# Linear-attention block with layer normalization and a router-selected expert FFN

A Trainium2 kernel in raw Bass for eight cores, and a series of changes to it. Each change is traced through the code, then its result is given.

The first phase normalizes `x`, projects keys and values for 16 groups of 512 rows, and sums `exp` key features times values into `ctxacc`. The second runs 148 slots on PE and 149 on SP, ACT and DVE: PE projects queries and forms `num`, DVE divides in `att`, SP transposes into `attT`, PE applies `proj`, DVE adds the residual, and DVE, or ACT for the tiles in `Y_ACT`, normalizes into `y`. The sum of `y` picks one expert, whose weights Pool loads, and `f1` and `f2` run the FFN in tiles of 256 or 512 rows through `P1`, `P2` and the ring `hb`. Each engine has its own program, SBUF regions are reused at fixed offsets between phases, and only the explicit semaphore waits order one engine against another.

## The inputs

The reference program's inputs, by name, type and shape, before any split over the cores:

~~~text
L0_attn_x: float32 [8, 8192, 1024]
L0_attn_Wq: float32 [1024, 1024]
L0_attn_bq: float32 [1024]
L0_attn_Wk: float32 [1024, 1024]
L0_attn_bk: float32 [1024]
L0_attn_Wv: float32 [1024, 1024]
L0_attn_bv: float32 [1024]
L0_attn_Wproj: float32 [1024, 1024]
L0_attn_bproj: float32 [1024]
L0_attn_wq_feat: float32 [64, 256]
L0_attn_wk_feat: float32 [64, 256]
L0_ffn_Wr: float32 [1024, 8]
L0_ffn_br: float32 [8]
L0_ffn_W1: float32 [8, 1024, 4096]
L0_ffn_b1: float32 [8, 4096]
L0_ffn_W2: float32 [8, 4096, 1024]
L0_ffn_b2: float32 [8, 1024]
~~~

## The kernel

This version passes the check below.

~~~python
import contextlib
import numpy as np
import ml_dtypes
import concourse.bass as bass
import concourse.mybir as mybir
from concourse.bass_utils import run_bass_kernel_spmd
F32 = mybir.dt.float32
BF16 = mybir.dt.bfloat16
I32 = mybir.dt.int32
AF = mybir.ActivationFunctionType
ALU = mybir.AluOpType
AXX = mybir.AxisListType.X
N_CORES = 8
SEQ = 8192
D = 1024
H = 16
FD = 256
DFF = 4096
NEXP = 8
TG = 512
NG = SEQ // TG
NSUB = SEQ // 128
NU = 8 * NG
TC = 256
NCT = SEQ // TC
LAG_Q = 7
LAG_N = 2
LAG_P = 12
RING = 4
NSLOT = NU + LAG_P + 8
Y_ACT = range(52, 63)
KB = 1024
SMALL0 = 16512
MAIN0 = 20352
MAIN_END = MAIN0 + 204 * KB
W1_BLOCKS = [(0, 1), (1, 2), (2, 3), (3, 4), (4, 6), (6, 8),
             (8, 12), (12, 16), (16, 24), (24, 32)]
W2_BLOCKS = [(0, 8), (8, 18), (18, 25), (25, 32)]
TILES = [(0, 1), (2,)] + [(h, h + 1) for h in range(3, NCT - 1, 2)] + [(NCT - 1,)]
F1_ORDER = [(t, fc) for f0, f1e in W1_BLOCKS for t in range(2) for fc in range(f0, f1e)]
F1_ORDER += [(t, fc) for t in range(2, len(TILES)) for fc in range(32)]
F1_POS = {tf: i for i, tf in enumerate(F1_ORDER)}
F1_DONE = [max(F1_POS[(t, fc)] for fc in range(32)) + 1 for t in range(len(TILES))]
TILE_OF = {h: t for t, hs in enumerate(TILES) for h in hs}
def build_program():
    nc = bass.Bass("TRN2", target_bir_lowering=False)
    x_d = nc.dram_tensor("x", [SEQ, D], F32, kind="ExternalInput")
    wq_d = nc.dram_tensor("wq", [2, 128, 8, 512], F32, kind="ExternalInput")
    wk_d = nc.dram_tensor("wk", [2, 128, 8, 512], F32, kind="ExternalInput")
    wv_d = nc.dram_tensor("wv", [2, 128, 8, 512], F32, kind="ExternalInput")
    wp_d = nc.dram_tensor("wp", [2, 128, 8, 512], F32, kind="ExternalInput")
    bc_d = nc.dram_tensor("bcols", [128, 16], F32, kind="ExternalInput")
    bvr_d = nc.dram_tensor("bvrep", [128, D], F32, kind="ExternalInput")
    bpr_d = nc.dram_tensor("bprep", [128, D], F32, kind="ExternalInput")
    wqf_d = nc.dram_tensor("wqf", [128, FD], F32, kind="ExternalInput")
    wkf_d = nc.dram_tensor("wkf", [128, FD], F32, kind="ExternalInput")
    wr_d = nc.dram_tensor("wr", [128, 512], F32, kind="ExternalInput")
    rc_d = nc.dram_tensor("rconst", [128, 24], F32, kind="ExternalInput")
    w1_d = nc.dram_tensor("w1", [NEXP * 32, 128, D], F32, kind="ExternalInput")
    b1_d = nc.dram_tensor("b1", [NEXP * 32, 128], F32, kind="ExternalInput")
    w2_d = nc.dram_tensor("w2", [NEXP * DFF, D], F32, kind="ExternalInput")
    b2_d = nc.dram_tensor("b2", [NEXP * 32, 32], F32, kind="ExternalInput")
    eye_d = nc.dram_tensor("eyebf", [128, 128], BF16, kind="ExternalInput")
    out_d = nc.dram_tensor("out", [SEQ, D], F32, kind="ExternalOutput")
    x1_scr = nc.dram_tensor("x1scr", [SEQ, D], F32, kind="Internal")
    xn_scr = nc.dram_tensor("xnscr", [NG, 128, 8, TG], BF16, kind="Internal")
    y_scr = nc.dram_tensor("yscr", [SEQ, D], BF16, kind="Internal")
    ctx = contextlib.ExitStack()
    def at(name, shape, dt, off):
        return nc.alloc_sbuf_tensor_at(name, shape, dt, offset=off)
    small_at = [SMALL0]
    def small(name, shape, dt):
        n = 4 * int(np.prod(shape[1:]))
        t = at(name, shape, dt, small_at[0])
        small_at[0] += (n + 31) // 32 * 32
        assert small_at[0] <= MAIN0
        return t
    def main(name, shape, dt, kb):
        return at(name, shape, dt, MAIN0 + int(kb * KB))
    def sem(name):
        return ctx.enter_context(nc.semaphore(name))
    epscol = small("epscol", [128, 1], F32)
    seq128 = small("seq128", [128, 128], F32)
    part = small("part", [128, 1], F32)
    self32 = small("self32", [128, 136], F32)
    selb = small("selb", [128, 136], BF16)
    dsm = small("dsm", [128, 8], F32)
    rec = small("rec", [128, 8], F32)
    rc = small("rconst_s", [128, 24], F32)
    cand = small("cand", [128, 8], F32)
    smax = small("smax", [128, 1], F32)
    eseli = small("eseli", [128, 1], I32)
    b1selT = small("b1selT", [128, 32], F32)
    bcols = small("bcols_s", [128, 16], F32)
    bkc, bqc = bcols[:, 0:8], bcols[:, 8:16]
    warm = small("warm", [128, 1], F32)
    bst = small("bst", [128, 48], F32)
    mv = [small(f"mv{i}", [128, 8], F32) for i in range(2)]
    lnv = [small(f"lnv{i}", [128, 4], F32) for i in range(2)]
    rstd = [small(f"rstd{i}", [128, 4], F32) for i in range(2)]
    bsty = small("bsty", [128, 48], F32)
    mvy = small("mvy", [128, 8], F32)
    lnvy = small("lnvy", [128, 4], F32)
    rstdy = small("rstdy", [128, 4], F32)
    nmy = small("nmy", [128, 4], F32)
    nmry = small("nmry", [128, 4], F32)
    wk = main("wk_s", [128, 2, 8, 512], BF16, 0)
    wv = main("wv_s", [128, 2, 8, 512], BF16, 16)
    wq = main("wq_s", [128, 2, 8, 512], BF16, 32)
    wp = main("wp_s", [128, 2, 8, 512], BF16, 48)
    xnT = [main(f"xnT{i}", [128, 8, TG], BF16, 64 + 8 * i) for i in range(2)]
    kT = main("kT", [128, 8, TG], BF16, 80)
    v = [main(f"v{i}", [128, 4, H, 65], BF16, 88 + 8.125 * i) for i in range(2)]
    kp = [main(f"kp{i}", [128, 2, 1024], BF16, 104.25 + 4 * i) for i in range(2)]
    ctxacc = main("ctxacc", [128, 32, 65], F32, 112.25)
    xa = [main(f"xa{i}", [128, D], F32, 128.25 + 4 * i) for i in range(8)]
    xn = [main(f"xn{i}", [128, 4, D], BF16, 160.25 + 8 * i) for i in range(2)]
    bvrep = main("bvrep_s", [128, D], F32, 176.25)
    attk = [main(f"attk{i}", [128, 4, D], BF16, 8 * i) for i in range(2)]
    yacc = main("yacc", [128, D], F32, 122)
    attT = [main(f"attT{i}", [128, 8, TG], BF16, 16 + 8 * i) for i in range(2)]
    qT = main("qT", [128, 8, TG], BF16, 80)
    xb = [main(f"xb{i}", [128, D], F32, 88 + 4 * i) for i in range(8)]
    wr = main("wr_s", [128, 512], F32, 120)
    qp = [main(f"qp{i}", [128, 2048], BF16, 128.25 + 4 * i) for i in range(RING)]
    y = [main(f"y{i}", [128, D], BF16, 172.25 + 2 * i) for i in range(8)]
    b0 = 188.25
    eye = main("eye", [128, 128], BF16, b0)
    wqf = main("wqf_s", [128, FD], BF16, b0 + 0.25)
    wkf = main("wkf_s", [128, FD], BF16, b0 + 0.75)
    ctxT = main("ctxT", [128, 32, 65], BF16, b0 + 1.25)
    bprep = main("bprep_s", [128, D], F32, b0 + 7.25)
    dsb = main("dsb", [128, TG], F32, b0 + 11.25)
    w1 = main("w1_s", [128, 32, 8, 128], BF16, 0)
    yta = main("yta", [128, 8, 2 * TC], BF16, 64)
    ytb = main("ytb", [128, 8, TC], BF16, 72)
    x1c = [main(f"x1c{i}", [128, D], F32, 76 + 4 * i) for i in range(3)]
    b2rep = main("b2rep", [128, D], F32, 88)
    w2a = main("w2a", [128, 18, D], BF16, 92)
    w2b = main("w2b", [128, 14, D], BF16, 176)
    w2 = [w2a[:, i, :] for i in range(18)] + [w2b[:, i, :] for i in range(14)]
    hb = [main(f"hb{i}", [128, 32, TC], BF16, 128 + 16 * i) for i in range(3)]
    PF = [ctx.enter_context(nc.psum_tensor(f"pf{i}", [128, 1024], F32)) for i in range(2)]
    PK = ctx.enter_context(nc.psum_tensor("pk", [128, 512], F32))
    PV = ctx.enter_context(nc.psum_tensor("pv", [128, 512], F32))
    PN = ctx.enter_context(nc.psum_tensor("pn", [128, 1024], F32))
    PC, PT = PN[:, 0:512], PN[:, 512:1024]
    W_ALT = NU - LAG_P - LAG_Q + 1
    PTb = [b.bitcast(BF16) for b in (PT, PC, PF[1][:, 0:512], PF[1][:, 512:1024])]
    PNv = PN[:, :].rearrange("p (b c) -> p b c", c=512)[:, :, 0:260
                                                        ].rearrange("p b (k d) -> p b k d", d=65)
    PKV = [PK[:, :], PV[:, :]]
    P1 = [PF[0][:, 0:512], PF[0][:, 512:1024], PF[1][:, 0:512], PF[1][:, 512:1024]]
    P2 = [PK[:, :], PV[:, :], PC, PT]
    s_eye = sem("s_eye")
    s_bc = sem("s_bcols")
    s_bv = sem("s_bv")
    s_const = sem("s_const")
    s_wkf = sem("s_wkf")
    s_wqf = sem("s_wqf")
    s_wk = [sem(f"s_wk{i}") for i in range(2)]
    s_wv = [sem(f"s_wv{i}") for i in range(2)]
    s_wq = sem("s_wq")
    s_wp = sem("s_wp")
    s_ms = sem("s_memset")
    s_d = sem("s_dve_chain")
    s_xa = [sem(f"s_xa{i}") for i in range(8)]
    s_va = sem("s_va")
    s_ln = sem("s_ln")
    s_rstd = sem("s_rstd")
    s_aff = sem("s_aff")
    s_tp = sem("s_tp")
    s_tev = sem("s_tev")
    s_xtr = [sem(f"s_xtr{i}") for i in range(2)]
    s_xst = [sem(f"s_xst{i}") for i in range(2)]
    s_kmm = sem("s_kmm")
    s_kev = sem("s_kev")
    s_vmm = sem("s_vmm")
    s_vev = sem("s_vev")
    s_kf = sem("s_kf")
    s_kexp = sem("s_kexp")
    s_ctx = sem("s_ctx")
    s_cev = sem("s_cev")
    s_xnl = [sem(f"s_xnl{i}") for i in range(2)]
    s_qmm = sem("s_qmm")
    s_qev = sem("s_qev")
    s_qf = sem("s_qf")
    s_qexp = sem("s_qexp")
    s_n = sem("s_n")
    s_att = sem("s_att")
    s_atr = [sem(f"s_atr{i}") for i in range(4)]
    s_pr = sem("s_pr")
    s_xb = [sem(f"s_xb{i}") for i in range(8)]
    s_xbp = sem("s_xbp")
    s_x1 = sem("s_x1")
    s_x1st = [sem(f"s_x1st{i}") for i in range(8)]
    s_vy = sem("s_vy")
    s_rstdy = sem("s_rstdy")
    s_yd = sem("s_y_dve")
    s_ya = sem("s_y_act")
    s_nmr = sem("s_nmr")
    s_yacc = sem("s_yacc")
    s_ysm = sem("s_ysm")
    s_wr = sem("s_wr")
    s_yst = [sem(f"s_yst{i}") for i in range(8)]
    s_rdve = sem("s_router_dve")
    s_rpe = sem("s_router_pe")
    s_gb1 = sem("s_gb1")
    s_gb2 = sem("s_gb2")
    s_gw1 = [sem(f"s_gw1_{i}") for i in range(len(W1_BLOCKS))]
    s_gw2 = [sem(f"s_gw2_{i}") for i in range(4)]
    s_yta = sem("s_yta")
    s_ytb = sem("s_ytb")
    s_x1c = [sem(f"s_x1c{i}") for i in range(3)]
    s_f1 = sem("s_f1")
    s_hev = sem("s_hev")
    s_f2 = sem("s_f2")
    s_oc = sem("s_oc")
    s_ost = [sem(f"s_ost{i}") for i in range(3)]
    N_CONST = 2
    def p_bank(w):
        return PK[:, :] if w >= W_ALT and w % 2 == 1 else PV[:, :]
    def wait_y(eng, n):
        if n in Y_ACT:
            eng.wait_ge(s_ya, n - Y_ACT[0] + 1)
        elif n < Y_ACT[0]:
            eng.wait_ge(s_yd, n + 1)
        else:
            eng.wait_ge(s_yd, n + 1 - len(Y_ACT))
    def sp_prog(sp):
        def load_xa(n):
            if n >= 8:
                sp.wait_ge(s_aff, n - 7)
            sp.dma_start(out=xa[n % 8][:, :], in_=x_d[n * 128:(n + 1) * 128, :]
                         ).then_inc(s_xa[n % 8], 16)
        def load_xn(g):
            sp.wait_ge(s_xst[g % 2], 16 * (NG // 2))
            if g < 2:
                sp.wait_ge(s_vmm, 8 * (NG - 1 + g))
            else:
                sp.wait_ge(s_qmm, 8 * (g - 1))
            sp.dma_start(out=xnT[g % 2][:, :, :], in_=xn_scr[g]).then_inc(s_xnl[g % 2], 16)
        sp.dma_start(out=eye[:, :], in_=eye_d[:, :]).then_inc(s_eye, 16)
        for n in range(4):
            load_xa(n)
        sp.dma_start(out=bcols[:, :], in_=bc_d[:, :]).then_inc(s_bc, 16)
        sp.wait_ge(s_wk[0], 16)
        sp.dma_start(out=bvrep[:, :], in_=bvr_d[:, :]).then_inc(s_bv, 16)
        for n in range(4, 8):
            load_xa(n)
        sp.wait_ge(s_wv[1], 16)
        for n in range(8, 16):
            load_xa(n)
        sp.dma_start(out=bprep[:, :], in_=bpr_d[:, :]).then_inc(s_const, 16)
        sp.dma_start(out=rc[:, :], in_=rc_d[:, :]).then_inc(s_const, 16)
        for g in range(NG):
            if 4 <= g + 2 < NG:
                for s in range(4):
                    load_xa(4 * (g + 2) + s)
            if g < 2:
                sp.wait_ge(s_tev, 8 * (g + 1))
            else:
                for s in range(4):
                    sp.wait_ge(s_aff, 4 * g + s + 1)
                    if s == 0:
                        sp.wait_ge(s_kmm, 8 * (g - 1))
                        sp.wait_ge(s_vmm, 8 * (g - 1))
                        sp.wait_ge(s_xst[g % 2], 16 * (g // 2))
                    sp.dma_start_transpose(out=xnT[g % 2][:, :, s * 128:(s + 1) * 128],
                                           in_=xn[g % 2][:, s, :]).then_inc(s_xtr[g % 2], 16)
                sp.wait_ge(s_xtr[g % 2], 64 * (g // 2))
            sp.dma_start(out=xn_scr[g], in_=xnT[g % 2][:, :, :]).then_inc(s_xst[g % 2], 16)
        load_xn(0)
        load_xn(1)
        for u in range(NSLOT + 1):
            if u % 8 == 1 and 2 <= (u + 15) // 8 < NG:
                load_xn((u + 15) // 8)
            if u % 2 == 1 and 0 <= (u - LAG_P + 8) // 2 < NSUB:
                n = (u - LAG_P + 8) // 2
                if n < 8:
                    sp.wait_ge(s_cev, NU)
                    sp.wait_ge(s_qf, 2 * (u - 2))
                else:
                    wait_y(sp, n - 8)
                    sp.wait_ge(s_x1st[n % 8], 16 * (n // 8))
                sp.dma_start(out=xb[n % 8][:, :], in_=x_d[n * 128:(n + 1) * 128, :]
                             ).then_inc(s_xb[n % 8], 16)
            if u >= 10 and (u - 10) % 8 < 4 and (u - 10) // 8 < NG:
                g, s = (u - 10) // 8, (u - 10) % 8
                sp.wait_ge(s_att, 8 * (g + 1))
                if g >= 2:
                    sp.wait_ge(s_pr, 8 * (g - 1))
                sp.dma_start_transpose(out=attT[g % 2][:, :, s * 128:(s + 1) * 128],
                                       in_=attk[g % 2][:, s, :]).then_inc(s_atr[s], 16)
            if u % 2 == 0 and 0 <= (u - LAG_P - 2) // 2 < NSUB:
                n = (u - LAG_P - 2) // 2
                sp.wait_ge(s_x1, 2 * n + 2)
                sp.dma_start(out=x1_scr[n * 128:(n + 1) * 128, :], in_=xb[n % 8][:, :]
                             ).then_inc(s_x1st[n % 8], 16)
            w = u - LAG_P - 6
            if w >= 0 and w % 4 < 2 and w // 4 < NSUB // 2:
                n = 2 * (w // 4) + w % 4
                wait_y(sp, n)
                sp.dma_start(out=y_scr[n * 128:(n + 1) * 128, :], in_=y[n % 8][:, :]
                             ).then_inc(s_yst[n % 8], 16)
            if u == 3:
                sp.wait_ge(s_cev, NU)
                sp.dma_start(out=wr[:, :], in_=wr_d[:, :]).then_inc(s_wr, 16)
            if u in (NU - 9, NU - 8, NU - 1):
                t = (NU - 9, NU - 8, NU - 1).index(u)
                sp.wait_ge(s_qmm, NU if t == 2 else NU - 8)
                load_yt(sp, t, t)
        sp.wait_ge(s_gw1[5], 16)
        for n in range(3):
            load_x1(sp, n)
        for h in range(NCT):
            if h == 0:
                sp.wait_ge(s_f1, F1_DONE[1])
                load_yt(sp, 3, 0)
                load_yt(sp, 4, 1)
                load_yt(sp, NCT - 1, 2)
            elif h % 2 == 0 and h + 4 < NCT:
                sp.wait_ge(s_f1, F1_DONE[TILE_OF[h + 3] - 1])
                load_yt(sp, h + 3, 0)
                load_yt(sp, h + 4, 1)
            for n in (2 * h, 2 * h + 1):
                sp.wait_ge(s_oc, 2 * n + 2)
                sp.dma_start(out=out_d[n * 128:(n + 1) * 128, :], in_=x1c[n % 3][:, :]
                             ).then_inc(s_ost[n % 3], 16)
                if n + 3 < NSUB:
                    sp.wait_ge(s_ost[n % 3], 16 * (n // 3 + 1))
                    load_x1(sp, n + 3)
        for i in range(3):
            sp.wait_ge(s_ost[i], 16 * len(range(i, NSUB, 3)))
    def load_yt(sp, h, i):
        for n in (2 * h, 2 * h + 1):
            sp.wait_ge(s_yst[n % 8], 16 * (n // 8 + 1))
        if i == 2:
            sp.dma_start_transpose(out=ytb[:, :, :], in_=y_scr[h * TC:(h + 1) * TC, :]
                                   ).then_inc(s_ytb, 16)
        else:
            sp.dma_start_transpose(out=yta[:, :, i * TC:(i + 1) * TC],
                                   in_=y_scr[h * TC:(h + 1) * TC, :]).then_inc(s_yta, 16)
    def load_x1(sp, n):
        sp.wait_ge(s_x1st[n % 8], 16 * (n // 8 + 1))
        sp.dma_start(out=x1c[n % 3][:, :], in_=x1_scr[n * 128:(n + 1) * 128, :]
                     ).then_inc(s_x1c[n % 3], 16)
    def act_prog(act):
        n_ln = [0]
        def rstd_of(s_var, n_var, var, ln, out, s_out):
            act.wait_ge(s_var, n_var)
            act.activation(ln, var, AF.Ln, bias=epscol[:, :], scale=1.0).then_inc(s_ln, 1)
            n_ln[0] += 1
            act.wait_ge(s_ln, n_ln[0])
            act.activation(out, ln, AF.Exp, bias=0.0, scale=-0.5).then_inc(s_out, 1)
        def rstd_0(s):
            rstd_of(s_va, s + 1, mv[0][:, 2 * s + 1:2 * s + 2], lnv[0][:, s:s + 1],
                    rstd[0][:, s:s + 1],
                    s_rstd)
        def rstd_a(g):
            rstd_of(s_va, 4 * (g + 1), mv[g % 2][:, 1:8:2], lnv[g % 2][:, 0:4],
                    rstd[g % 2][:, 0:4], s_rstd)
        def rstd_y(j):
            s = 2 * (j % 2)
            rstd_of(s_vy, 2 * (j + 1), mvy[:, 2 * s + 1:2 * s + 4:2], lnvy[:, s:s + 2],
                    rstdy[:, s:s + 2], s_rstdy)
        def rstd_y1(n):
            s = n % 4
            rstd_of(s_vy, n + 1, mvy[:, 2 * s + 1:2 * s + 2], lnvy[:, s:s + 1],
                    rstdy[:, s:s + 1], s_rstdy)
        def apply_y(n):
            s = n % 4
            c = 2 * (n - Y_ACT[0])
            act.activation(nmy[:, s:s + 1], mvy[:, 2 * s:2 * s + 1], AF.Copy, bias=0.0,
                           scale=-1.0).then_inc(s_nmr, 1)
            act.wait_ge(s_rstdy, n // 2 + 1 + n // (NSUB - 1))
            act.wait_ge(s_nmr, c + 1)
            act.activation(nmry[:, s:s + 1], nmy[:, s:s + 1], AF.Identity, bias=0.0,
                           scale=rstdy[:, s:s + 1]).then_inc(s_nmr, 1)
            act.wait_ge(s_nmr, c + 2)
            act.wait_ge(s_yacc, n - 7)
            act.wait_ge(s_yst[n % 8], 16 * (n // 8))
            act.activation(y[n % 8][:, :], xb[n % 8][:, :], AF.Identity,
                           bias=nmry[:, s:s + 1], scale=rstdy[:, s:s + 1]).then_inc(s_ya, 1)
        def t_ev(g, p):
            n, s, half = 8 * g + p, p // 2, p % 2
            act.wait_ge(s_tp, n + 1)
            act.activation(xnT[g][:, 4 * half:4 * half + 4, s * 128:(s + 1) * 128],
                           PTb[n % 4][:, 0:512].rearrange("p (c t) -> p c t", t=128),
                           AF.Copy).then_inc(s_tev, 1)
        def k_ev(g, p):
            act.wait_ge(s_kmm, 8 * g + p + 1)
            act.activation(kT[:, p, :], PKV[p % 2] if g == 0 else PK[:, :], AF.Identity, bias=bkc[:, p:p + 1], scale=1.0
                           ).then_inc(s_kev, 1)
        def k_exp(g, p):
            n = 8 * g + p
            for par in range(2):
                act.wait_ge(s_kf, 2 * n + par + 1)
                if par == 0 and n >= 2:
                    act.wait_ge(s_ctx, n - 1)
                act.activation(kp[p % 2][:, par, :], PF[par][:, :], AF.Exp).then_inc(s_kexp, 1)
        def q_ev(n):
            act.wait_ge(s_qmm, n + 1)
            act.activation(qT[:, n % 8, :], PK[:, :], AF.Identity,
                           bias=bqc[:, n % 8:n % 8 + 1], scale=1.0).then_inc(s_qev, 1)
        def q_exp(u, fc):
            act.wait_ge(s_qf, 2 * u + fc + 1)
            if fc == 0 and u >= RING:
                act.wait_ge(s_n, u - RING + 1)
            act.activation(qp[u % RING][:, fc * 1024:(fc + 1) * 1024], PF[fc][:, :], AF.Exp
                           ).then_inc(s_qexp, 1)
        act.wait_ge(s_ms, 1)
        act.activation(warm[:, :], epscol[:, :], AF.Ln, bias=epscol[:, :], scale=1.0)
        rstd_0(0)
        for s in range(1, 4):
            rstd_0(s)
            t_ev(0, 2 * s - 2)
            t_ev(0, 2 * s - 1)
        t_ev(0, 6)
        t_ev(0, 7)
        act.wait_ge(s_bc, 16)
        for p in range(8):
            k_ev(0, p)
        rstd_a(1)
        for p in range(8):
            t_ev(1, p)
        for g in range(NG):
            for p in range(8):
                if g == 0 and p == 1:
                    rstd_a(2)
                k_exp(g, p)
                if g + 1 < NG:
                    k_ev(g + 1, p)
                elif p >= 1:
                    if p == 1:
                        act.wait_ge(s_const, 16 * N_CONST)
                    q_ev(p - 1)
                if p == 4 and g + 3 < NG:
                    rstd_a(g + 3)
        for u in range(NSLOT + 1):
            if u + LAG_Q < NU:
                q_ev(u + LAG_Q)
            if u < NU:
                q_exp(u, 0)
                q_exp(u, 1)
            w = u - LAG_P - 4
            if w == NU - 4:
                rstd_y1(NSUB - 2)
                apply_y(NSUB - 2)
                rstd_y1(NSUB - 1)
            elif w >= 0 and w % 4 == 0 and w < NU:
                rstd_y(w // 4)
                for n in (w // 2, w // 2 + 1):
                    if n in Y_ACT:
                        apply_y(n)
        act.wait_ge(s_gb1, 16)
        for n, (t, fc) in enumerate(F1_ORDER):
            act.wait_ge(s_f1, n + 1)
            for i, h in enumerate(TILES[t]):
                i_h = act.activation(hb[h % 3][:, fc, :], P1[n % 4][:, i * TC:(i + 1) * TC],
                                     AF.Relu, bias=b1selT[:, fc:fc + 1], scale=1.0)
            i_h.then_inc(s_hev, 1)
    def dve_prog(dve):
        n_d = [0]
        def mark(ins):
            n_d[0] += 1
            ins.then_inc(s_d, 1)
            return n_d[0]
        def stats_a(g, s):
            n = 4 * g + s
            dve.wait_ge(s_xa[n % 8], 16 * (n // 8 + 1))
            b = 12 * s
            dve.bn_stats(bst[:, b:b + 6], xa[n % 8][:, 0:512])
            c = mark(dve.bn_stats(bst[:, b + 6:b + 12], xa[n % 8][:, 512:1024]))
            dve.wait_ge(s_d, c)
            dve.bn_aggr(mv[g % 2][:, 2 * s:2 * s + 2],
                        bst[:, b:b + 12].rearrange("p (a b) -> p a b", b=6)
                        ).then_inc(s_va, 1)
        def apply_a(g, s):
            n = 4 * g + s
            if g == 0:
                dve.wait_ge(s_rstd, s + 1)
            elif s == 0:
                dve.wait_ge(s_rstd, g + 4)
            if g in (2, 3):
                dve.wait_ge(s_tp, 8 * (g - 2) + 2 * s + 2)
            elif g >= 4 and s == 0:
                dve.wait_ge(s_xtr[g % 2], 64 * (g // 2 - 1))
            dve.tensor_scalar(xn[g % 2][:, s, :], xa[n % 8][:, :],
                              mv[g % 2][:, 2 * s:2 * s + 1], rstd[g % 2][:, s:s + 1], ALU.subtract, ALU.mult).then_inc(s_aff, 1)
        def c_acc(g, p):
            src = PC[:, 0:260].rearrange("p (a b) -> p a b", b=65)
            dst = ctxacc[:, 4 * p:4 * p + 4, :]
            dve.wait_ge(s_ctx, 8 * g + p + 1)
            if g == 0:
                dve.tensor_copy(dst, src).then_inc(s_cev, 1)
            else:
                dve.wait_ge(s_cev, 8 * (g - 1) + p + 1)
                if g < NG - 1:
                    dve.tensor_tensor(dst, src, dst, ALU.add).then_inc(s_cev, 1)
                else:
                    dve.tensor_tensor(ctxT[:, 4 * p:4 * p + 4, :], src, dst, ALU.add
                                      ).then_inc(s_cev, 1)
        def v_ev(g, p):
            s, half = p % 4, p // 4
            if g == 0 and p == 0:
                dve.wait_ge(s_bv, 16)
            dve.wait_ge(s_vmm, 8 * g + p + 1)
            dve.tensor_tensor(v[g % 2][:, s, half * 8:half * 8 + 8, 0:64],
                              (PKV[p % 2] if g == 0 else PV[:, :])
                              .rearrange("p (a b) -> p a b", b=64),
                              bvrep[:, half * 512:half * 512 + 512]
                              .rearrange("p (a b) -> p a b", b=64), ALU.add).then_inc(s_vev, 1)
        def att(n):
            g, p = n // 8, n % 8
            dve.wait_ge(s_n, n + 1)
            c = mark(dve.tensor_scalar(dsm[:, :].rearrange("p (b k) -> p b k", k=4),
                                       PNv[:, :, :, 64], 1e-6, None, ALU.add))
            dve.wait_ge(s_d, c)
            c = mark(dve.reciprocal(rec[:, :], dsm[:, :]))
            dve.wait_ge(s_d, c)
            if p == 0 and g >= 2:
                for s in range(4):
                    dve.wait_ge(s_atr[s], 16 * (g - 1))
            dve.tensor_tensor(attk[g % 2][:, :, p * 128:(p + 1) * 128]
                              .rearrange("p s (b d) -> p b s d", d=64),
                              PNv[:, :, :, 0:64],
                              rec[:, :].rearrange("p (b k) -> p b k", k=4).unsqueeze(3)
                              .to_broadcast([128, 2, 4, 64]), ALU.mult).then_inc(s_att, 1)
        def x1_ev(w):
            n, half = w // 2, w % 2
            dve.wait_ge(s_pr, w + 1)
            if half == 0:
                dve.wait_ge(s_xbp, n + 1)
            dst = xb[n % 8][:, half * 512:half * 512 + 512]
            dve.tensor_tensor(dst, p_bank(w), dst, ALU.add).then_inc(s_x1, 1)
        def stats_y(w):
            n, half = w // 2, w % 2
            s = n % 4
            b = 12 * s
            dve.wait_ge(s_x1, w + 1)
            c = mark(dve.bn_stats(bsty[:, b + 6 * half:b + 6 * half + 6],
                                  xb[n % 8][:, half * 512:half * 512 + 512]))
            if half == 1:
                dve.wait_ge(s_d, c)
                if n >= 4:
                    dve.wait_ge(s_rstdy, (n - 4) // 2 + 1)
                if n - 4 in Y_ACT:
                    dve.wait_ge(s_nmr, 2 * (n - 4 - Y_ACT[0]) + 1)
                dve.bn_aggr(mvy[:, 2 * s:2 * s + 2],
                            bsty[:, b:b + 12].rearrange("p (a b) -> p a b", b=6)
                            ).then_inc(s_vy, 1)
        def apply_y(n):
            s = n % 4
            dve.wait_ge(s_rstdy, n // 2 + 1 + n // (NSUB - 1))
            if n >= 8:
                dve.wait_ge(s_yacc, n - 7)
                dve.wait_ge(s_yst[n % 8], 16 * (n // 8))
            dve.tensor_scalar(y[n % 8][:, :], xb[n % 8][:, :], mvy[:, 2 * s:2 * s + 1],
                              rstdy[:, s:s + 1], ALU.subtract, ALU.mult).then_inc(s_yd, 1)
        dve.memset(epscol[:, :], 1e-5).then_inc(s_ms, 1)
        for i in range(2):
            dve.memset(v[i][:, :, :, 64:65], 1.0).then_inc(s_ms, 1)
        dve.memset(seq128[:, :], float(SEQ)).then_inc(s_ms, 1)
        for t in (self32, selb):
            dve.memset(t[:, 0:8], 0.0).then_inc(s_ms, 1)
            dve.memset(t[:, 8:16], 1.0).then_inc(s_ms, 1)
            dve.memset(t[:, 16:136], 0.0).then_inc(s_ms, 1)
        stats_a(0, 0)
        for s in range(1, 4):
            stats_a(0, s)
            apply_a(0, s - 1)
        apply_a(0, 3)
        for p in range(8):
            v_ev(0, p)
            if p % 2 == 1:
                stats_a(1, p // 2)
        for s in range(4):
            apply_a(1, s)
        for s in range(4):
            stats_a(2, s)
        for g in range(NG):
            for p in range(8):
                if p > 0:
                    c_acc(g, p - 1)
                elif g > 0:
                    c_acc(g - 1, 7)
                if g + 1 < NG:
                    v_ev(g + 1, p)
                if g == 0 and 1 <= p < 5:
                    apply_a(2, p - 1)
                if g + 3 < NG:
                    if p < 4:
                        stats_a(g + 3, p)
                    else:
                        apply_a(g + 3, p - 4)
        for u in range(NSLOT + 1):
            if u == 0:
                c_acc(NG - 1, 7)
            if 0 <= u - LAG_N < NU:
                att(u - LAG_N)
            if 0 <= u - LAG_P < NU:
                x1_ev(u - LAG_P)
                stats_y(u - LAG_P)
            w = u - LAG_P - 5
            if w >= 0 and w % 4 < 2 and w // 4 < NSUB // 2:
                n = 2 * (w // 4) + w % 4
                if n not in Y_ACT:
                    apply_y(n)
        dve.wait_ge(s_wr, 16)
        dve.wait_ge(s_ysm, 1)
        dve.scalar_tensor_tensor(dsb[:, :], PT, 1.0, wr[:, :], ALU.mult,
                                 ALU.mult, accum_out=part[:, :]).then_inc(s_rdve, 1)
        dve.wait_ge(s_rpe, 1)
        c = mark(dve.reduce_max(smax[:, :], PF[0][:, 0:8], axis=AXX))
        dve.wait_ge(s_d, c)
        c = mark(dve.scalar_tensor_tensor(cand[:, :], PF[0][:, 0:8], smax[:, :], rc[:, 8:16],
                                          ALU.is_ge, ALU.mult))
        dve.wait_ge(s_d, c)
        dve.reduce_max(eseli[:, :], cand[:, :], axis=AXX).then_inc(s_rdve, 1)
        dve.wait_ge(s_gb2, 16)
        for n in range(NSUB):
            xt = x1c[n % 3]
            dve.wait_ge(s_x1c[n % 3], 16 * (n // 3 + 1))
            c = mark(dve.tensor_tensor(xt[:, :], xt[:, :], b2rep[:, :], ALU.add))
            dve.wait_ge(s_d, c)
            for half in range(2):
                dve.wait_ge(s_f2, 2 * n + half + 1)
                dst = xt[:, half * 512:half * 512 + 512]
                dve.tensor_tensor(dst, P2[2 * (n % 2) + half], dst, ALU.add).then_inc(s_oc, 1)
    def pe_prog(pe):
        def t_a(g, p):
            n, s, half = 8 * g + p, p // 2, p % 2
            if half == 0:
                pe.wait_ge(s_aff, 4 * g + s + 1)
            if n >= 4:
                pe.wait_ge(s_tev, n - 3)
            for c in range(4):
                c0 = (4 * half + c) * 128
                i_t = pe.transpose(PTb[n % 4][:, c * 128:(c + 1) * 128],
                                   xn[g % 2][:, s, c0:c0 + 128], eye[:, :])
            i_t.then_inc(s_tp, 1)
        def k_proj(g, p):
            if p == 0 and g < 2:
                pe.wait_ge(s_tev, 8 * (g + 1))
            elif p == 0:
                pe.wait_ge(s_xtr[g % 2], 64 * (g // 2))
            if g == 0:
                if p >= 2:
                    pe.wait_ge(s_kev, p - 1)
            elif g == 1 and p == 0:
                pe.wait_ge(s_vev, 8)
            else:
                pe.wait_ge(s_kev, 8 * g + p)
            if g == 0 and p % 4 == 0:
                pe.wait_ge(s_wk[p // 4], 16)
            for dc in range(8):
                i_k = pe.matmul(PKV[p % 2] if g == 0 else PK[:, :],
                                wk[:, p // 4, dc, (p % 4) * 128:(p % 4) * 128 + 128],
                                xnT[g % 2][:, dc, :], start=(dc == 0), stop=(dc == 7))
            i_k.then_inc(s_kmm, 1)
        def v_proj(g, p):
            s, half = p % 4, p // 4
            if g == 0 and s == 0:
                pe.wait_ge(s_wv[half], 16)
            if g == 0 and p < 2:
                pe.wait_ge(s_kev, 7 + p)
            elif g == 0:
                pe.wait_ge(s_vev, p - 1)
            else:
                pe.wait_ge(s_vev, 8 * g + p)
            for dc in range(8):
                i_v = pe.matmul(PKV[p % 2] if g == 0 else PV[:, :], xnT[g % 2][:, dc, s * 128:(s + 1) * 128],
                                wv[:, half, dc, :],
                                start=(dc == 0), stop=(dc == 7))
            i_v.then_inc(s_vmm, 1)
        def k_feat(g, p):
            n = 8 * g + p
            pe.wait_ge(s_kev, n + 1)
            if n >= 1:
                pe.wait_ge(s_kexp, 2 * n)
            for s in range(4):
                for par in range(2):
                    i_f = pe.matmul(PF[par][:, s * 256:(s + 1) * 256],
                                    kT[64 * par:64 * par + 64, p, s * 128:(s + 1) * 128],
                                    wkf[64 * par:64 * par + 64, :], start=True, stop=True)
                    if s == 3:
                        i_f.then_inc(s_kf, 1)
        def k_ctx(g, p):
            n = 8 * g + p
            pe.wait_ge(s_kexp, 2 * n + 2)
            if p == 0:
                pe.wait_ge(s_vev, 8 * (g + 1))
            if n >= 1:
                pe.wait_ge(s_cev, n)
            for i in range(4):
                par, fc = i // 2, i % 2
                for s in range(4):
                    f0 = s * 256 + fc * 128
                    i_c = pe.matmul(PC[:, 65 * i:65 * i + 65],
                                    kp[p % 2][:, par, f0:f0 + 128],
                                    v[g % 2][:, s, 2 * p + par, :],
                                    start=(s == 0), stop=(s == 3))
            i_c.then_inc(s_ctx, 1)
        def q_proj(n):
            g, p = n // 8, n % 8
            if p == 0:
                pe.wait_ge(s_xnl[g % 2], 16 * (g // 2 + 1))
            if n == 0:
                pe.wait_ge(s_wq, 16)
                pe.wait_ge(s_kev, NU)
            else:
                pe.wait_ge(s_qev, n)
            for dc in range(8):
                i_q = pe.matmul(PK[:, :], wq[:, p // 4, dc, (p % 4) * 128:(p % 4) * 128 + 128],
                                xnT[g % 2][:, dc, :], start=(dc == 0), stop=(dc == 7))
            i_q.then_inc(s_qmm, 1)
        def q_feat(u):
            pe.wait_ge(s_qev, u + 1)
            for fc in range(2):
                if u >= 1:
                    pe.wait_ge(s_qexp, 2 * u - 1 + fc)
                elif fc == 0:
                    pe.wait_ge(s_kexp, 2 * NU)
                for par in range(2):
                    i_f = pe.matmul(PF[fc][:, par * 512:(par + 1) * 512],
                                    wqf[64 * par:64 * par + 64, fc * 128:(fc + 1) * 128],
                                    qT[64 * par:64 * par + 64, u % 8, :], start=True, stop=True)
                i_f.then_inc(s_qf, 1)
        def num(n):
            p = n % 8
            pe.wait_ge(s_cev, NU)
            if n >= 1:
                pe.wait_ge(s_att, n)
            pe.wait_ge(s_qexp, 2 * n + 2)
            for par in range(2):
                for s in range(4):
                    c0 = par * 512 + s * 65
                    for fc in range(2):
                        f0 = fc * 1024 + par * 512 + s * 128
                        i_n = pe.matmul(PN[:, c0:c0 + 65], qp[n % RING][:, f0:f0 + 128],
                                        ctxT[:, 4 * p + 2 * par + fc, :],
                                        start=(fc == 0), stop=(fc == 1))
            i_n.then_inc(s_n, 1)
        def proj(w):
            g, s, half = w // 8, (w % 8) // 2, w % 2
            if half == 0:
                pe.wait_ge(s_atr[s], 16 * (g + 1))
            if w == 0:
                pe.wait_ge(s_wp, 16)
                pe.wait_ge(s_vev, NU)
            elif w > W_ALT + 1:
                pe.wait_ge(s_x1, w - 1)
            elif w >= W_ALT and w % 2 == 1:
                pe.wait_ge(s_qev, NU)
            else:
                pe.wait_ge(s_x1, w)
            for dc in range(8):
                i_p = pe.matmul(p_bank(w), attT[g % 2][:, dc, s * 128:(s + 1) * 128],
                                wp[:, half, dc, :],
                                start=(dc == 0), stop=(dc == 7))
            i_p.then_inc(s_pr, 1)
        def y_sum0():
            pe.wait_ge(s_yacc, NSUB - 8)
            for half in range(2):
                pe.matmul(PT, self32[:, 8 - 8 * half:136 - 8 * half],
                          yacc[:, half * 512:half * 512 + 512], start=False, stop=False)
        def y_sum(n):
            if n == NSUB - 8:
                pe.wait_ge(s_ms, 10)
                pe.wait_ge(s_att, NU)
            wait_y(pe, n)
            for half in range(2):
                i_s = pe.matmul(PT, selb[:, 8 - 8 * half:136 - 8 * half],
                                y[n % 8][:, half * 512:half * 512 + 512],
                                start=(n == NSUB - 8 and half == 0),
                                stop=(n == NSUB - 1 and half == 1))
            if n == NSUB - 1:
                i_s.then_inc(s_ysm, 1)
        pe.wait_ge(s_eye, 16)
        for p in range(8):
            t_a(0, p)
        for p in range(8):
            k_proj(0, p)
        for p in range(8):
            v_proj(0, p)
        for p in range(8):
            t_a(1, p)
        pe.wait_ge(s_tev, 16)
        pe.wait_ge(s_wkf, 16)
        pe.wait_ge(s_ms, 3)
        for g in range(NG):
            for p in range(8):
                k_feat(g, p)
                if g + 1 < NG:
                    k_proj(g + 1, p)
                elif p >= 1:
                    q_proj(p - 1)
                if p > 0:
                    k_ctx(g, p - 1)
                elif g > 0:
                    k_ctx(g - 1, 7)
                if g + 1 < NG:
                    v_proj(g + 1, p)
        pe.wait_ge(s_wqf, 16)
        for u in range(NSLOT):
            if 0 <= u - LAG_N < NU:
                num(u - LAG_N)
            if 0 <= u - LAG_P < NU:
                proj(u - LAG_P)
            if u + LAG_Q < NU:
                q_proj(u + LAG_Q)
            if u == 0:
                k_ctx(NG - 1, 7)
            if u < NU:
                q_feat(u)
            if u - LAG_P in (NU - 5, NU - 1):
                n = NSUB - 8 if u - LAG_P == NU - 5 else NSUB - 6
                y_sum(n)
                y_sum(n + 1)
        y_sum0()
        for n in range(NSUB - 4, NSUB):
            y_sum(n)
        pe.wait_ge(s_const, 16 * N_CONST)
        pe.matmul(PF[0][:, 0:8], seq128[:, :], rc[:, 0:8], start=True, stop=False)
        pe.wait_ge(s_rdve, 1)
        pe.matmul(PF[0][:, 0:8], part[:, 0:1].to_broadcast([128, 128]), rc[:, 16:24],
                  start=False, stop=True).then_inc(s_rpe, 1)
        pe.wait_ge(s_x1, NU)
        for i in range(60):
            pe.matmul(PV[:, 0:128], selb[:, 0:128], selb[:, 8:136], start=True, stop=True)
        def f1(t, fc):
            n = F1_POS[(t, fc)]
            if n >= 4:
                pe.wait_ge(s_hev, n - 3)
            yt = yta if len(TILES[t]) == 2 else ytb
            for dc in range(8):
                i_f = pe.matmul(P1[n % 4][:, 0:TC * len(TILES[t])], w1[:, fc, dc, :],
                                yt[:, dc, :], start=(dc == 0), stop=(dc == 7))
            i_f.then_inc(s_f1, 1)
        def f2(h, k, fc0, fc1):
            st, half = k // 2, k % 2
            for fc in range(fc0, fc1):
                i_f = pe.matmul(P2[k], hb[h % 3][:, fc, st * 128:(st + 1) * 128],
                                w2[fc][:, half * 512:half * 512 + 512],
                                start=(fc == 0), stop=(fc == 31))
            if fc1 == 32:
                i_f.then_inc(s_f2, 1)
        for b, (f0, f1e) in enumerate(W1_BLOCKS):
            pe.wait_ge(s_gw1[b], 16)
            for t in range(2):
                if b == 0 and t == 0:
                    pe.wait_ge(s_yta, 32)
                elif b == 0:
                    pe.wait_ge(s_ytb, 16)
                for fc in range(f0, f1e):
                    f1(t, fc)
        for h in range(NCT):
            pe.wait_ge(s_hev, F1_DONE[TILE_OF[h]])
            if h == 0:
                for q, (f0, f1e) in enumerate(W2_BLOCKS):
                    pe.wait_ge(s_gw2[q], 16)
                    for k in range(4):
                        f2(0, k, f0, f1e)
            else:
                for k in range(4):
                    pe.wait_ge(s_oc, 4 * (h - 1) + k + 1)
                    f2(h, k, 0, 32)
            if h % 2 == 1 and h + 2 < NCT:
                t = TILE_OF[h + 2]
                if len(TILES[t]) == 2:
                    pe.wait_ge(s_yta, 32 * t)
                else:
                    pe.wait_ge(s_ytb, 32)
                for fc in range(32):
                    f1(t, fc)
    def pool_prog(pool):
        def y_add(n):
            wait_y(pool, n)
            if n == 0:
                pool.tensor_copy(yacc[:, :], y[0][:, :]).then_inc(s_yacc, 1)
            else:
                pool.wait_ge(s_yacc, n)
                pool.tensor_tensor(yacc[:, :], yacc[:, :], y[n % 8][:, :], ALU.add
                                   ).then_inc(s_yacc, 1)
        pool.wait_ge(s_xa[0], 16)
        for i in range(2):
            pool.dma_start(out=wk[:, i, :, :], in_=wk_d[i]).then_inc(s_wk[i], 16)
        pool.dma_start(out=wkf[:, :], in_=wkf_d[:, :]).then_inc(s_wkf, 16)
        for i in range(2):
            pool.dma_start(out=wv[:, i, :, :], in_=wv_d[i]).then_inc(s_wv[i], 16)
        pool.dma_start(out=wqf[:, :], in_=wqf_d[:, :]).then_inc(s_wqf, 16)
        pool.wait_ge(s_kmm, 32)
        pool.dma_start(out=wq[:, :, :, :], in_=wq_d.rearrange("i p d c -> p i d c")).then_inc(s_wq, 16)
        pool.wait_ge(s_kmm, 48)
        pool.dma_start(out=wp[:, :, :, :], in_=wp_d.rearrange("i p d c -> p i d c")).then_inc(s_wp, 16)
        pool.wait_ge(s_const, 16 * N_CONST)
        pool.wait_ge(s_kmm, NU)
        for n in range(NSUB):
            pool.wait_ge(s_xb[n % 8], 16 * (n // 8 + 1))
            pool.tensor_tensor(xb[n % 8][:, :], xb[n % 8][:, :], bprep[:, :], ALU.add
                               ).then_inc(s_xbp, 1)
            if n >= 8:
                y_add(n - 8)
        pool.wait_ge(s_rdve, 2)
        r = pool.value_load(eseli[0:1, 0:1])
        for b, (f0, f1e) in enumerate(W1_BLOCKS):
            pool.dma_start(out=w1[:, f0:f1e, :, :],
                           in_=w1_d[bass.ds(r + f0, f1e - f0), :, :]
                           .rearrange("f p (d c) -> p f d c", c=128)).then_inc(s_gw1[b], 16)
            if b == 0:
                pool.dma_start(out=b1selT[:, :],
                               in_=b1_d[bass.ds(r, 32), :].rearrange("a (b f) -> (a b) f", f=32)
                               ).then_inc(s_gb1, 16)
        for i in range(8):
            pool.wait_ge(s_x1st[i], 16 * (NSUB // 8))
        pool.dma_start(out=b2rep[:, :],
                       in_=b2_d[bass.ds(r, 32), :].rearrange("a b -> (a b)")
                       .unsqueeze(0).partition_broadcast(128)
                       ).then_inc(s_gb2, 16)
        for i in range(8):
            pool.wait_ge(s_yst[i], 16 * (NSUB // 8))
        w2_src = w2_d.rearrange("(k p) c -> p k c", p=128)
        for q, (f0, f1e) in enumerate(W2_BLOCKS):
            dst = w2a[:, f0:f1e, :] if f1e <= 18 else w2b[:, f0 - 18:f1e - 18, :]
            pool.dma_start(out=dst, in_=w2_src[:, bass.ds(r + f0, f1e - f0), :]
                           ).then_inc(s_gw2[q], 16)
    with nc.Block() as block:
        block.sync(sp_prog)
        block.scalar(act_prog)
        block.vector(dve_prog)
        block.tensor(pe_prog)
        block.gpsimd(pool_prog)
    ctx.close()
    return nc
_NC_CACHE = {}
def _get_nc():
    if "nc" not in _NC_CACHE:
        _NC_CACHE["nc"] = build_program()
    return _NC_CACHE["nc"]
def _stage_inputs(L0_attn_x, L0_attn_Wq, L0_attn_bq, L0_attn_Wk, L0_attn_bk, L0_attn_Wv,
                  L0_attn_bv, L0_attn_Wproj, L0_attn_bproj, L0_attn_wq_feat,
                  L0_attn_wk_feat, L0_ffn_Wr, L0_ffn_br, L0_ffn_W1, L0_ffn_b1,
                  L0_ffn_W2, L0_ffn_b2):
    f32 = np.float32
    def c(a):
        return np.ascontiguousarray(np.asarray(a, dtype=f32))
    def rows(a):
        return np.ascontiguousarray(np.broadcast_to(c(a).reshape(1, -1), (128, a.size)))
    x = c(L0_attn_x)
    wqf = np.ascontiguousarray(np.concatenate([c(L0_attn_wq_feat)] * 2, axis=0))
    wkf = np.ascontiguousarray(np.concatenate([c(L0_attn_wk_feat)] * 2, axis=0))
    eyebf = np.eye(128, dtype=np.float32).astype(ml_dtypes.bfloat16)
    wrt = c(L0_ffn_Wr).T
    wr = np.zeros((128, 512), dtype=f32)
    wr[0:NEXP] = wrt[:, 0:512]
    wr[NEXP:2 * NEXP] = wrt[:, 512:1024]
    rconst = np.zeros((128, 24), dtype=f32)
    rconst[0, 0:8] = c(L0_ffn_br)
    rconst[:, 8:16] = 32.0 * (7.0 - np.arange(8, dtype=f32))[None, :]
    for j in range(2):
        rconst[NEXP * j:NEXP * (j + 1), 16:24] = np.eye(NEXP, dtype=f32)
    def halves(a):
        return np.ascontiguousarray(c(a).reshape(8, 128, 2, 512).transpose(2, 1, 0, 3))
    common = {
        "wq": halves(L0_attn_Wq), "wk": halves(L0_attn_Wk), "wv": halves(L0_attn_Wv),
        "wp": halves(L0_attn_Wproj), "bcols": np.ascontiguousarray(np.concatenate(
            [c(L0_attn_bk).reshape(8, 128).T, c(L0_attn_bq).reshape(8, 128).T], axis=1)),
        "bvrep": rows(L0_attn_bv), "bprep": rows(L0_attn_bproj),
        "wqf": wqf, "wkf": wkf, "wr": wr, "rconst": rconst,
        "w1": np.ascontiguousarray(c(L0_ffn_W1)[::-1].reshape(NEXP, 8, 128, 32, 128)
                                   .transpose(0, 3, 2, 1, 4)).reshape(NEXP * 32, 128, D),
        "b1": np.ascontiguousarray(c(L0_ffn_b1)[::-1].reshape(NEXP, 32, 128).transpose(0, 2, 1)
                                   ).reshape(NEXP * 32, 128),
        "w2": np.ascontiguousarray(c(L0_ffn_W2)[::-1]).reshape(NEXP * DFF, D),
        "b2": np.ascontiguousarray(c(L0_ffn_b2)[::-1]).reshape(NEXP * 32, 32),
        "eyebf": eyebf,
    }
    in_maps = []
    for core in range(N_CORES):
        m = dict(common)
        m["x"] = np.ascontiguousarray(x[core])
        in_maps.append(m)
    return in_maps
def kernel(**inputs):
    nc = _get_nc()
    in_maps = _stage_inputs(**inputs)
    res = run_bass_kernel_spmd(nc, in_maps, core_ids=list(range(N_CORES)))
    out = np.stack([np.asarray(r["out"], dtype=np.float32) for r in res.results], axis=0)
    return out
~~~

## The check

Each version is built for the chip and then run in the instruction-level simulator with its race detector on. The run must end, and the outputs must be finite and agree with the reference within bounds. A version can fail by a data race (a PSUM bank conflict among them), a semaphore race, a deadlock, NaN or inf, wrong values, a read of memory that it has not written, or a refusal by the build. The simulator fills memory that was never written with NaN and refuses most reads of bytes that still belong to an earlier tile.

## Change 1, to the kernel above

~~~diff
--- before.py
+++ after.py
@@ -28,7 +28,7 @@
 LAG_P = 12
 RING = 4
 NSLOT = NU + LAG_P + 8
-Y_ACT = range(52, 63)
+Y_ACT = range(56, 63)
 KB = 1024
 SMALL0 = 16512
 MAIN0 = 20352
@@ -285,13 +285,11 @@
                     sp.wait_ge(s_x1st[n % 8], 16 * (n // 8))
                 sp.dma_start(out=xb[n % 8][:, :], in_=x_d[n * 128:(n + 1) * 128, :]
                              ).then_inc(s_xb[n % 8], 16)
-            if u >= 10 and (u - 10) % 8 < 4 and (u - 10) // 8 < NG:
-                g, s = (u - 10) // 8, (u - 10) % 8
-                sp.wait_ge(s_att, 8 * (g + 1))
-                if g >= 2:
-                    sp.wait_ge(s_pr, 8 * (g - 1))
-                sp.dma_start_transpose(out=attT[g % 2][:, :, s * 128:(s + 1) * 128],
-                                       in_=attk[g % 2][:, s, :]).then_inc(s_atr[s], 16)
+            if 10 <= u < NU + 2 and (u - 10) % 8 < 4:
+                tr_att(sp, (u - 10) // 8, (u - 10) % 8)
+            elif u == NU + 2:
+                for s in range(4):
+                    tr_att(sp, NG - 1, s)
             if u % 2 == 0 and 0 <= (u - LAG_P - 2) // 2 < NSUB:
                 n = (u - LAG_P - 2) // 2
                 sp.wait_ge(s_x1, 2 * n + 2)
@@ -319,10 +317,11 @@
                 load_yt(sp, 3, 0)
                 load_yt(sp, 4, 1)
                 load_yt(sp, NCT - 1, 2)
-            elif h % 2 == 0 and h + 4 < NCT:
-                sp.wait_ge(s_f1, F1_DONE[TILE_OF[h + 3] - 1])
-                load_yt(sp, h + 3, 0)
-                load_yt(sp, h + 4, 1)
+            elif h == 3 or (h % 2 == 0 and 4 <= h < NCT - 4):
+                a = h + 3 - h % 2
+                sp.wait_ge(s_f1, F1_DONE[TILE_OF[a] - 1])
+                load_yt(sp, a, 0)
+                load_yt(sp, a + 1, 1)
             for n in (2 * h, 2 * h + 1):
                 sp.wait_ge(s_oc, 2 * n + 2)
                 sp.dma_start(out=out_d[n * 128:(n + 1) * 128, :], in_=x1c[n % 3][:, :]
@@ -332,6 +331,12 @@
                     load_x1(sp, n + 3)
         for i in range(3):
             sp.wait_ge(s_ost[i], 16 * len(range(i, NSUB, 3)))
+    def tr_att(sp, g, s):
+        sp.wait_ge(s_att, 8 * (g + 1))
+        if g >= 1:
+            sp.wait_ge(s_pr, 8 * (g - 1) + 2 * s + 1)
+        sp.dma_start_transpose(out=attT[g % 2][:, :, s * 128:(s + 1) * 128],
+                               in_=attk[g % 2][:, s, :]).then_inc(s_atr[s], 16)
     def load_yt(sp, h, i):
         for n in (2 * h, 2 * h + 1):
             sp.wait_ge(s_yst[n % 8], 16 * (n // 8 + 1))
@@ -421,7 +426,9 @@
         act.wait_ge(s_bc, 16)
         for p in range(8):
             k_ev(0, p)
-        rstd_a(1)
+        for s in range(4):
+            rstd_of(s_va, 5 + s, mv[1][:, 2 * s + 1:2 * s + 2], lnv[1][:, s:s + 1],
+                    rstd[1][:, s:s + 1], s_rstd)
         for p in range(8):
             t_ev(1, p)
         for g in range(NG):
@@ -454,6 +461,8 @@
                     if n in Y_ACT:
                         apply_y(n)
         act.wait_ge(s_gb1, 16)
+        for i in range(2):
+            act.wait_ge(s_yst[i], 16 * (NSUB // 8))
         for n, (t, fc) in enumerate(F1_ORDER):
             act.wait_ge(s_f1, n + 1)
             for i, h in enumerate(TILES[t]):
@@ -478,10 +487,10 @@
                         ).then_inc(s_va, 1)
         def apply_a(g, s):
             n = 4 * g + s
-            if g == 0:
-                dve.wait_ge(s_rstd, s + 1)
+            if g < 2:
+                dve.wait_ge(s_rstd, 4 * g + s + 1)
             elif s == 0:
-                dve.wait_ge(s_rstd, g + 4)
+                dve.wait_ge(s_rstd, g + 7)
             if g in (2, 3):
                 dve.wait_ge(s_tp, 8 * (g - 2) + 2 * s + 2)
             elif g >= 4 and s == 0:
@@ -571,12 +580,16 @@
             stats_a(0, s)
             apply_a(0, s - 1)
         apply_a(0, 3)
-        for p in range(8):
-            v_ev(0, p)
-            if p % 2 == 1:
-                stats_a(1, p // 2)
+        v_ev(0, 0)
         for s in range(4):
-            apply_a(1, s)
+            v_ev(0, s + 1)
+            stats_a(1, s)
+            if s >= 1:
+                apply_a(1, s - 1)
+        v_ev(0, 5)
+        apply_a(1, 3)
+        v_ev(0, 6)
+        v_ev(0, 7)
         for s in range(4):
             stats_a(2, s)
         for g in range(NG):
@@ -627,7 +640,7 @@
             for half in range(2):
                 dve.wait_ge(s_f2, 2 * n + half + 1)
                 dst = xt[:, half * 512:half * 512 + 512]
-                dve.tensor_tensor(dst, P2[2 * (n % 2) + half], dst, ALU.add).then_inc(s_oc, 1)
+                dve.tensor_tensor(dst, (P1 if n // 2 == 1 else P2)[2 * (n % 2) + half], dst, ALU.add).then_inc(s_oc, 1)
     def pe_prog(pe):
         def t_a(g, p):
             n, s, half = 8 * g + p, p // 2, p % 2
@@ -784,8 +797,9 @@
             k_proj(0, p)
         for p in range(8):
             v_proj(0, p)
-        for p in range(8):
-            t_a(1, p)
+            if p >= 4:
+                t_a(1, 2 * p - 8)
+                t_a(1, 2 * p - 7)
         pe.wait_ge(s_tev, 16)
         pe.wait_ge(s_wkf, 16)
         pe.wait_ge(s_ms, 3)
@@ -841,7 +855,7 @@
         def f2(h, k, fc0, fc1):
             st, half = k // 2, k % 2
             for fc in range(fc0, fc1):
-                i_f = pe.matmul(P2[k], hb[h % 3][:, fc, st * 128:(st + 1) * 128],
+                i_f = pe.matmul(P1[k] if h == 1 else P2[k], hb[h % 3][:, fc, st * 128:(st + 1) * 128],
                                 w2[fc][:, half * 512:half * 512 + 512],
                                 start=(fc == 0), stop=(fc == 31))
             if fc1 == 32:
@@ -855,17 +869,24 @@
                     pe.wait_ge(s_ytb, 16)
                 for fc in range(f0, f1e):
                     f1(t, fc)
-        for h in range(NCT):
+        pe.wait_ge(s_hev, F1_DONE[0])
+        for q, (f0, f1e) in enumerate(W2_BLOCKS):
+            pe.wait_ge(s_gw2[q], 16)
+            for h in range(2):
+                if q == 0 and h == 1:
+                    pe.wait_ge(s_hev, F1_DONE[1])
+                for k in range(4):
+                    f2(h, k, f0, f1e)
+        for h in range(2, NCT):
             pe.wait_ge(s_hev, F1_DONE[TILE_OF[h]])
-            if h == 0:
-                for q, (f0, f1e) in enumerate(W2_BLOCKS):
-                    pe.wait_ge(s_gw2[q], 16)
-                    for k in range(4):
-                        f2(0, k, f0, f1e)
-            else:
-                for k in range(4):
-                    pe.wait_ge(s_oc, 4 * (h - 1) + k + 1)
-                    f2(h, k, 0, 32)
+            for k in range(4):
+                pe.wait_ge(s_oc, k + 1 if h == 2 else 4 * (h - 1) + k + 1)
+                f2(h, k, 0, 32)
+            if h == 2:
+                pe.wait_ge(s_oc, 8)
+                pe.wait_ge(s_yta, 64)
+                for fc in range(32):
+                    f1(2, fc)
             if h % 2 == 1 and h + 2 < NCT:
                 t = TILE_OF[h + 2]
                 if len(TILES[t]) == 2:
~~~

It reschedules normalization, attention-tail and FFN work: `f2` for `h == 1` accumulates in `P1` beside `h == 0`, `f1(2, fc)` moves after `f2(2)`, `attT` transposes go through `tr_att`, and `Y_ACT` shrinks. Two things are to be checked: whether every `P1` bank is drained before `f2(1)` and `f1(2)` overwrite it, and whether the `s_pr` counts awaited in `tr_att` are reachable without a circular wait.

`F1_DONE[1]` is 64, and ACT raises `s_hev` once per entry of `F1_ORDER` after reading `P1[n % 4]`. The first `f2` for `h == 1` stands behind `pe.wait_ge(s_hev, F1_DONE[1])`, so all 64 evacuations precede it, while `h == 0` fills the other four banks, `P2`. DVE's increments 5 to 8 of `s_oc` are its reads of `P1` for `n // 2 == 1`, and `f1(2, fc)` follows `pe.wait_ge(s_oc, 8)`. Every bank is drained before reuse.

For g from 1 to 14, SP calls `tr_att(sp, g, s)` in slot 10 + 8g + s and awaits `proj(8(g-1) + 2s)`, PE slot 8g + 4 + 2s. That `proj` needs a transpose from SP slot 8g + 2 + s and `xb` loads issued by slot 8g + 1. Group 15 goes out whole in slot 130; its largest count, 119, needs `proj(118)`, whose transpose left in slot 125 and whose last `xb` load, n = 58, in slot 121. Every producer lies behind SP, so no circle closes.

ACT also awaits 128 on `s_yst[0]` and `s_yst[1]` before `hb[2]` covers `y[0]` and `y[1]`.

Verdict: it passes the check.

Result: the version passed the check.

## Change 2, on top of change 1

~~~diff
--- before.py
+++ after.py
@@ -28,7 +28,7 @@
 LAG_P = 12
 RING = 4
 NSLOT = NU + LAG_P + 8
-Y_ACT = range(56, 63)
+Y_ACT = range(52, 63)
 KB = 1024
 SMALL0 = 16512
 MAIN0 = 20352
@@ -285,11 +285,13 @@
                     sp.wait_ge(s_x1st[n % 8], 16 * (n // 8))
                 sp.dma_start(out=xb[n % 8][:, :], in_=x_d[n * 128:(n + 1) * 128, :]
                              ).then_inc(s_xb[n % 8], 16)
-            if 10 <= u < NU + 2 and (u - 10) % 8 < 4:
-                tr_att(sp, (u - 10) // 8, (u - 10) % 8)
-            elif u == NU + 2:
-                for s in range(4):
-                    tr_att(sp, NG - 1, s)
+            if u >= 10 and (u - 10) % 8 < 4 and (u - 10) // 8 < NG:
+                g, s = (u - 10) // 8, (u - 10) % 8
+                sp.wait_ge(s_att, 8 * (g + 1))
+                if g >= 2:
+                    sp.wait_ge(s_pr, 8 * (g - 1))
+                sp.dma_start_transpose(out=attT[g % 2][:, :, s * 128:(s + 1) * 128],
+                                       in_=attk[g % 2][:, s, :]).then_inc(s_atr[s], 16)
             if u % 2 == 0 and 0 <= (u - LAG_P - 2) // 2 < NSUB:
                 n = (u - LAG_P - 2) // 2
                 sp.wait_ge(s_x1, 2 * n + 2)
@@ -331,12 +333,6 @@
                     load_x1(sp, n + 3)
         for i in range(3):
             sp.wait_ge(s_ost[i], 16 * len(range(i, NSUB, 3)))
-    def tr_att(sp, g, s):
-        sp.wait_ge(s_att, 8 * (g + 1))
-        if g >= 1:
-            sp.wait_ge(s_pr, 8 * (g - 1) + 2 * s + 1)
-        sp.dma_start_transpose(out=attT[g % 2][:, :, s * 128:(s + 1) * 128],
-                               in_=attk[g % 2][:, s, :]).then_inc(s_atr[s], 16)
     def load_yt(sp, h, i):
         for n in (2 * h, 2 * h + 1):
             sp.wait_ge(s_yst[n % 8], 16 * (n // 8 + 1))
@@ -461,8 +457,6 @@
                     if n in Y_ACT:
                         apply_y(n)
         act.wait_ge(s_gb1, 16)
-        for i in range(2):
-            act.wait_ge(s_yst[i], 16 * (NSUB // 8))
         for n, (t, fc) in enumerate(F1_ORDER):
             act.wait_ge(s_f1, n + 1)
             for i, h in enumerate(TILES[t]):
~~~

It restores the earlier `Y_ACT` range and inline `attT` transposes guarded by `s_pr >= 8 * (g - 1)`, and drops the ACT waits on `s_yst[0]` and `s_yst[1]`. Two things are to be checked: whether the last stores from `y[0]` and `y[1]` finish before ACT writes `hb[2]` over them, and whether `s_atr[s]` reaching `16 * (g + 1)` proves group `g`'s transpose landed.

`hb[2]` occupies 160 to 176 KB, and `y[0]` and `y[1]` start at 172.25 and 174.25 KB, so ACT covers them at `fc` 24 to 31. Their last stores, n = 56 and 57, leave SP in slots 130 and 131. ACT itself awaits only 112 on those semaphores. The inline transposes of group 15 for `s` 2 and 3 follow in slots 132 and 133. All have 128 rows on both sides and use 16 engines. The Trainium skill, in "DMA: Bandwidth & Descriptors", states that an engine's semaphore increment lands only after its earlier writes. `proj(124)` waits for `s_atr[2]` at 256, `f1` follows it on PE, and ACT waits on `s_f1`. Both stores are finished by then.

PE awaits 16 * (g + 1) at `proj(8g + 2s)`. The next increment of `s_atr[s]` is issued in SP slot 8g + 18 + s. In slot 8g + 14 + 2s, earlier for every `s` up to 3, the `x1_scr` store of n = 4g + s waits for `s_x1` at 8g + 2s + 2, which needs that `proj` complete. Only g + 1 transposes can feed PE's wait, so the full count proves that all landed.

Verdict: it passes the check.

Result: the version passed the check.

## Change 3, on top of change 1

~~~diff
--- before.py
+++ after.py
@@ -333,8 +333,8 @@
             sp.wait_ge(s_ost[i], 16 * len(range(i, NSUB, 3)))
     def tr_att(sp, g, s):
         sp.wait_ge(s_att, 8 * (g + 1))
-        if g >= 1:
-            sp.wait_ge(s_pr, 8 * (g - 1) + 2 * s + 1)
+        if g >= 2:
+            sp.wait_ge(s_pr, 8 * (g - 1))
         sp.dma_start_transpose(out=attT[g % 2][:, :, s * 128:(s + 1) * 128],
                                in_=attk[g % 2][:, s, :]).then_inc(s_atr[s], 16)
     def load_yt(sp, h, i):
~~~

It loosens the wait in `tr_att` from `s_pr >= 8 * (g - 1) + 2 * s + 1` for `g >= 1` to `s_pr >= 8 * (g - 1)` for `g >= 2`. Two things are to be checked: whether every `attT[g % 2]` slice has been read by group `g - 2`'s `proj` before it is overwritten, and whether successive transposes incrementing one `s_atr[s]` stay ordered by some wait.

The last `proj` of group g - 2 is w = 8(g - 1) - 1, and its completion brings `s_pr` to 8(g - 1). The new wait asks for exactly that count, so all slices of `attT[g % 2]` have been read before group g overwrites them. The data reuse holds.

Each `s_atr[s]` gains 16 per group, and PE awaits 16 * (g + 1) at `proj(8g + 2s)`. Group 15 is issued whole in SP slot 130. For `s` = 3 the preceding PE wait is `s_atr[3]` at 240, in `proj(118)`, PE slot 130. SP has by then seen `s_att` at 128, `s_pr` at 112, and `s_x1` at 116 from the store of n = 57 in slot 128. The strongest, `s_att`, follows `num(127)` in PE slot 129, one slot before that wait. The store whose `s_x1` wait covers `proj(118)`, n = 59, stands in slot 132.

Nothing orders the increment from 240 to 256 after PE's wait for 240. The Trainium skill, in "DMA: Bandwidth & Descriptors", says that two DMAs in flight on one semaphore let such a wait pass early, so slice 3 of group 14 could be read unlanded.

Verdict: it fails with a semaphore race.

Result: the version failed with a semaphore race.

~~~text
SemaphoreRace: SP (I-1116) increments semaphore 151:s_atr3 from 240 to 256 and is not ordered after PE (I-20202)'s wait for it >= 240, which can be met by SP (I-1086) (incremented it to 240) and also by this update: on hardware the wait may pass after either.
~~~

## Change 4, on top of change 2

~~~diff
--- before.py
+++ after.py
@@ -28,7 +28,7 @@
 LAG_P = 12
 RING = 4
 NSLOT = NU + LAG_P + 8
-Y_ACT = range(52, 63)
+Y_ACT = range(56, 63)
 KB = 1024
 SMALL0 = 16512
 MAIN0 = 20352
@@ -333,6 +333,12 @@
                     load_x1(sp, n + 3)
         for i in range(3):
             sp.wait_ge(s_ost[i], 16 * len(range(i, NSUB, 3)))
+    def tr_att(sp, g, s):
+        sp.wait_ge(s_att, 8 * (g + 1))
+        if g >= 1:
+            sp.wait_ge(s_pr, 8 * (g - 1) + 2 * s + 1)
+        sp.dma_start_transpose(out=attT[g % 2][:, :, s * 128:(s + 1) * 128],
+                               in_=attk[g % 2][:, s, :]).then_inc(s_atr[s], 16)
     def load_yt(sp, h, i):
         for n in (2 * h, 2 * h + 1):
             sp.wait_ge(s_yst[n % 8], 16 * (n // 8 + 1))
@@ -457,6 +463,8 @@
                     if n in Y_ACT:
                         apply_y(n)
         act.wait_ge(s_gb1, 16)
+        for i in range(2):
+            act.wait_ge(s_yst[i], 16 * (NSUB // 8))
         for n, (t, fc) in enumerate(F1_ORDER):
             act.wait_ge(s_f1, n + 1)
             for i, h in enumerate(TILES[t]):
~~~

It narrows `Y_ACT` to `range(56, 63)`, restores the ACT waits on `s_yst[0]` and `s_yst[1]` before the FFN, and defines `tr_att` without calling it, leaving the inline transposes. Two things are to be checked: whether the inline `s_att` and `s_pr` waits keep successive increments of each `s_atr[s]` ordered, and whether `s_yd`, `s_ya` and `s_nmr` counts match the new split.

The inline transpose of group g + 1, slice s, leaves in SP slot 8g + 18 + s. It must follow PE's wait on `s_atr[s]` at `proj(8g + 2s)`, PE slot 8g + 12 + 2s. Its `s_att` wait, 8(g + 2), needs `num(8g + 15)` in PE slot 8g + 17, which is past the waits of slices 0 to 2. Slice 3 waits in PE slot 8g + 18, and the `s_pr` count 8g does not reach it. There SP slot 8g + 20 decides: the `x1_scr` store of n = 4g + 3 awaits `s_x1` at 8g + 8, hence `proj(8g + 7)`, one slot before slice 3 leaves. For group 15 these are slots 132 and 133. All four semaphores stay ordered.

DVE now normalizes n = 0 to 55 and 63, giving `s_yd` 57; `wait_y` asks n + 1, and 64 - 7 = 57 for n = 63. ACT takes 56 to 62, giving `s_ya` 7. Each raises `s_nmr` twice, from c = 2 * (n - 56). `stats_y` for n = 60 to 63 awaits 1, 3, 5 and 7, when `mvy` of n - 4 has been read. The counts agree.

Verdict: it passes the check.

Result: the version passed the check.
